# A change to a kernel

A Trainium2 kernel in raw Bass. Each change is traced through the code before it is run; then its result is given, and at the end why.

## The inputs

From the reference program:

~~~python
kernel_name = 'mk_metaformer_d4_conv_nhwc256_r2_9624d7'
~~~

The reference program's inputs, by name, type and shape:

~~~text
x: float32 [8, 32, 32, 128]
L0_conv_w1: float32 [128, 16]
L0_conv_b1: float32 [16]
L0_conv_w2: float32 [16, 128]
L0_conv_b2: float32 [128]
L0_conv_gamma: float32 [128]
L0_conv_beta: float32 [128]
L0_conv_moving_mean: float32 [128]
L0_conv_moving_var: float32 [128]
L0_ffn_gate_w: float32 [128, 8]
L0_ffn_gate_b: float32 [8]
L0_ffn_w1: float32 [8, 128, 512]
L0_ffn_b1: float32 [8, 512]
L0_ffn_w2: float32 [8, 512, 128]
L0_ffn_b2: float32 [8, 128]
L1_conv_W1: float32 [128, 32]
L1_conv_b1: float32 [32]
L1_conv_W2: float32 [32, 72]
L1_conv_b2: float32 [72]
L1_ffn_Wg: float32 [128, 8]
L1_ffn_bg: float32 [8]
L1_ffn_W1: float32 [8, 128, 512]
L1_ffn_b1: float32 [8, 512]
L1_ffn_W2: float32 [8, 512, 128]
L1_ffn_b2: float32 [8, 128]
L2_conv_base_weight: float32 [128, 128]
L2_conv_spline_weight: float32 [128, 128, 9]
L2_conv_spline_scaler: float32 [128, 128]
L2_conv_bn_base_gamma: float32 [128]
L2_conv_bn_base_beta: float32 [128]
L2_conv_bn_base_mean: float32 [128]
L2_conv_bn_base_var: float32 [128]
L2_conv_bn_spline_gamma: float32 [128]
L2_conv_bn_spline_beta: float32 [128]
L2_conv_bn_spline_mean: float32 [128]
L2_conv_bn_spline_var: float32 [128]
L2_ffn_gate_w: float32 [128, 8]
L2_ffn_gate_b: float32 [8]
L2_ffn_W1: float32 [8, 128, 256]
L2_ffn_b1: float32 [8, 256]
L2_ffn_W2: float32 [8, 256, 128]
L2_ffn_b2: float32 [8, 128]
L3_conv_W: float32 [128, 128]
L3_ffn_gate_w: float32 [128, 16]
L3_ffn_gate_b: float32 [16]
L3_ffn_w1: float32 [16, 128, 256]
L3_ffn_w2: float32 [16, 128, 256]
L3_ffn_w3: float32 [16, 256, 128]
~~~

## The kernel

This version passes the check below. Parts that the changes do not touch are left out, as marked.

~~~python
from contextlib import ExitStack
import numpy as np
import concourse.bass as bass
from concourse import mybir
ALU = mybir.AluOpType
ACT = mybir.ActivationFunctionType
AX = mybir.AxisListType
F32 = mybir.dt.float32
BF16 = mybir.dt.bfloat16
I32 = mybir.dt.int32
P = 128
C = 128
B, HH, WW = 8, 32, 32
IMG = HH * WW
N = B * IMG
NT = N // P
TPB = IMG // P
# ... lines 18 to 23 left out
FFN = [
    dict(E=8, F=512, K=1, over_chosen=False, act=ACT.Relu, gated=False, capacity=1280, guard=True),
# ... lines 26 to 32 left out
        self.base = 0
class Chain:
    def __init__(self, eng, sem, before):
        self.eng, self.sem, self.before, self.n = eng, sem, before, 0
    def note(self, ins):
        self.n += 1
        ins.then_inc(self.sem.h, 1)
    def settle(self):
        self.eng.wait_ge(self.sem.h, self.before + self.n)
    def link(self, ins):
        self.note(ins)
        self.settle()
# ... lines 45 to 66 left out
class Core:
    def __init__(self, nc, ctx, ins, out):
# ... lines 69 to 74 left out
        self.ch = sb("channel_major", [P, B * 34 * 34])
        self.rows0 = sb("rows_first_choice", [P, NT, ROW])
        self.rows1 = sb("rows_second_choice", [P, NT, ROW])
        self.wts = sb("expert_weights", [P, 12288])
        self.ps = ctx.enter_context(nc.psum_tensor("psum", [P, 8, BANK], F32))
# ... lines 80 to 93 left out
        self.eps3, self.eps5, self.eps6, self.eps7 = (self.eps[:, j:j + 1] for j in range(4))
# ... lines 95 to 164 left out
def finish_stats(dve, k, ch, tiles=slice(0, NT)):
# ... lines 166 to 169 left out
    ch.note(dve.tensor_tensor(var4, col(1), col(4), ALU.subtract))
# ... lines 171 to 174 left out
    ch.link(dve.scalar_tensor_tensor(out=var4, in0=spare, scalar=4.0 / C, in1=var4, op0=ALU.mult, op1=ALU.add))
def norm_mixer(k, layer):
# ... lines 177 to 185 left out
    def when(name, n):
        return s[name].h, s[name].base + n
    with ExitStack() as ctx, nc.Block() as block:
# ... lines 189 to 206 left out
        def _(dve):
            if layer == 0:
                dve.memset(k.ch[:], 0.0).then_inc(s["border_cleared"].h, 1)
            for b in range(B):
                ch = Chain(dve, s["norm_step"], s["norm_step"].base + b * per)
# ... lines 212 to 220 left out
            ch = Chain(dve, s["norm_step"], s["norm_step"].base + B * per)
# ... lines 222 to 224 left out
            dve.reciprocal(k.rstd[:], k.rstd[:]).then_inc(s["rstd_ready"].h, 1)
# ... lines 226 to 228 left out
            for b in range(B):
                for t in (b * TPB + j for j in range(TPB) if j % 4 != 3):
                    ins = dve.tensor_scalar(k.xn[:, t, :], k.x[:, t, :], k.mean[:, t:t + 1], k.rstd[:, t:t + 1],
                                            ALU.subtract, ALU.mult)
# ... lines 233 to 245 left out
        def _(act):
            act.wait_ge(*when("norm_step", B * per + STAT_OPS))
            act.activation(k.rstd[:], k.var4[:], ACT.Sqrt, bias=k.eps6, scale=0.25).then_inc(s["root_ready"].h, 1)
# ... lines 249 to 251 left out
            def normalise(b):
                for t in range(b * TPB + 3, (b + 1) * TPB, 4):
                    ins = act.activation(k.xn[:, t, :], k.x[:, t, :], ACT.Identity, scale=k.rstd[:, t:t + 1],
                                         bias=k.var4[:, t:t + 1])
                ins.then_inc(s["norm_rest"].h, 1)
            def keep(b):
# ... lines 258 to 261 left out
                else:
                    ins = act.activation(k.ch[:, b * IMG:(b + 1) * IMG], turned.rearrange("p a n -> p (a n)"), ACT.Copy)
# ... lines 264 to 289 left out
class Router:
    BANK_A, BANK_B = 6, 7
    def __init__(self, k, layer, ctx, mixed, mixed_ready, room=None, scalar_norm=False, halves=None, folded=None):
# ... lines 293 to 324 left out
        self.turned = sb("turned_rows", [P, IMG])
# ... lines 326 to 354 left out
    def when(self, name, n):
        return self.s[name].h, self.s[name].base + n
# ... lines 357 to 419 left out
    def reset(self, dve):
        k, E, lo = self.k, self.E, self.first_tiles
        ch = Chain(dve, self.s["route_reset"], self.s["route_reset"].base)
# ... lines 423 to 437 left out
    def add_half(self, dve, b, h):
        k = self.k
        ch = Chain(dve, self.s["add_step"], self.s["add_step"].base + b * self.stat_ops + h * (1 + TPB // 2))
# ... lines 441 to 447 left out
    def add(self, dve, b):
# ... lines 449 to 454 left out
        ch = Chain(dve, self.s["add_step"], self.s["add_step"].base + b * self.stat_ops)
# ... lines 456 to 467 left out
    def norm(self, dve, b):
        k, tiles = self.k, slice(b * TPB, (b + 1) * TPB)
        dve.wait_ge(*self.when("route_root", b + 1))
        dve.reciprocal(k.rstd[:, tiles], k.rstd[:, tiles]).then_inc(self.s["route_rstd"].h, 1)
        dve.wait_ge(*self.when("route_rstd", b + 1))
        for t in range(b * TPB, (b + 1) * TPB):
            ins = dve.tensor_scalar(k.rows0[:, t, 0:C], k.x[:, t, :], k.mean[:, t:t + 1], k.rstd[:, t:t + 1],
                                    ALU.subtract, ALU.mult)
        ins.then_inc(self.s["rows_ready"].h, 1)
        self.address(dve, b)
    def invert(self, dve, b):
        k, tiles = self.k, slice(b * TPB, (b + 1) * TPB)
        dve.wait_ge(*self.when("route_root", b + 1))
        dve.reciprocal(k.rstd[:, tiles], k.rstd[:, tiles]).then_inc(self.s["route_rstd"].h, 1)
# ... lines 482 to 490 left out
    def choose(self, dve, b):
        k, E, K = self.k, self.E, self.K
        lg, lg2, oh, top, ex, msk = self.lg, self.lg2, self.oh, self.top, self.ex, self.msk
        ch = Chain(dve, self.s["choose_step"], self.s["choose_step"].base + b * self.choose_ops)
# ... lines 495 to 507 left out
        if K == 2:
# ... lines 509 to 512 left out
            ch.note(dve.tensor_tensor(ex[:, :, E], top[:, 2, :], top[:, 0, :], ALU.subtract))
        else:
            dve.tensor_copy(msk[:, 0:TPB, :], oh[0][:]).then_inc(self.s["chosen"].h, 1)
        ch.note(dve.tensor_tensor(ex[:, :, 0:E], lg[:], self.over_e(top[:, 0, :]), ALU.subtract))
        assert ch.n == self.choose_ops, ch.n
    def place(self, dve, b):
# ... lines 519 to 521 left out
        ch = Chain(dve, self.s["place_step"], self.s["place_step"].base + b * self.place_ops)
# ... lines 523 to 539 left out
        ch.link(dve.reciprocal(w0, wsum[:, 0, :]))
# ... lines 541 to 555 left out
        ch.note(dve.scalar_tensor_tensor(out=self.seg_tmp[:, 0, 0:n], in0=here, scalar=mine, in1=self.seg_step[:, 0:n],
                                         op0=ALU.is_le, op1=ALU.mult, accum_out=tile))
        ch.link(dve.scalar_tensor_tensor(out=self.seg_tmp[:, 1, 0:n], in0=here, scalar=mine, in1=jumps,
                                         op0=ALU.is_le, op1=ALU.mult, accum_out=row))
# ... lines 560 to 562 left out
    def plan_first(self, dve):
        k, E = self.k, self.E
        whole = self.seg_len[:, 0:E]
        ch = Chain(dve, self.s["plan_step"], self.s["plan_step"].base)
# ... lines 567 to 574 left out
    def plan_second(self, dve):
        k, E, n = self.k, self.E, 2 * self.E
        whole, start, jump = self.seg_len[:, 0:E], self.seg_start, self.seg_jump
        ch = Chain(dve, self.s["plan_step"], self.s["plan_step"].base + self.plan_ops)
# ... lines 579 to 586 left out
        ch.note(dve.tensor_tensor(self.seg_len[:, E:n], self.ntf[:], whole, ALU.subtract))
        ch.link(dve.scalar_tensor_tensor(out=start[:, E:n], in0=whole, scalar=float(P), in1=start[:, 0:E], op0=ALU.mult,
                                         op1=ALU.add))
        ch.note(dve.tensor_tensor_scan(self.seg_end[:], self.seg_ones[:], self.seg_len[:], 0.0, ALU.mult, ALU.add))
        ch.link(dve.tensor_tensor(jump[:], start[:, 1:n + 1], start[:, 0:n], ALU.subtract))
        ch.link(dve.scalar_tensor_tensor(out=jump[:], in0=self.seg_len[:], scalar=float(-P), in1=jump[:], op0=ALU.mult,
                                         op1=ALU.add))
# ... lines 594 to 601 left out
    def root(self, act, b):
        k, tiles = self.k, slice(b * TPB, (b + 1) * TPB)
        act.wait_ge(*self.when("add_step", (b + 1) * self.stat_ops))
        act.activation(k.rstd[:, tiles], k.var4[:, tiles], ACT.Sqrt, bias=k.eps5,
                       scale=0.25).then_inc(self.s["route_root"].h, 1)
    def normalise(self, act, b):
        k = self.k
        act.wait_ge(*self.when("route_rstd", 2 * b + 2))
        for t in range(b * TPB, (b + 1) * TPB):
            ins = act.activation(k.rows0[:, t, 0:C], k.x[:, t, :], ACT.Identity, scale=k.rstd[:, t:t + 1],
                                 bias=k.var4[:, t:t + 1])
# ... lines 613 to 666 left out
def expert_weight_loads(k, layer):
    f = FFN[layer]
    E, F = f["E"], f["F"]
    _, _, w1, b1, w2, b2 = ffn_inputs(k, layer)
# ... lines 671 to 675 left out
    return [(first[:, :, 0:F], w1.rearrange("e c f -> c e f")),
            (first[:, :, F:2 * F], b1.rearrange("e c f -> c e f")),
# ... lines 678 to 692 left out
class Experts:
    PSX, PSH, PSY = 0, 2, 4
    HB = 4
    def __init__(self, k, layer, ctx, route):
# ... lines 697 to 703 left out
        self.b1, self.b2 = (None, None) if f["gated"] else (ffn_inputs(k, layer)[3], ffn_inputs(k, layer)[5])
# ... lines 705 to 726 left out
        if self.b2 is not None:
            self.b2rows, self.wb = room(0, E, C), room(0, 4, C)
            self.bcol = ctx.enter_context(nc.sbuf_tensor(f"bias_columns_{layer}", [P, E * J], F32))
    def when(self, name, n):
        return self.s[name].h, self.s[name].base + n
# ... lines 732 to 752 left out
    def sync_early(self, sp):
        if self.b1 is not None:
            sp.dma_start(self.bcol[:], self.b1.rearrange("e (j h) -> h (e j)", h=P),
# ... lines 756 to 837 left out
    def scalar(self, act):
# ... lines 839 to 845 left out
        def activate(t, u):
# ... lines 847 to 857 left out
            for j in range(self.J):
                cols = slice(j * P, (j + 1) * P)
                ins = act.activation(self.hs[:, u % self.HB, cols], k.ps[:, self.PSH + u % 2, cols], f["act"],
                                     bias=self.bcol[:, bass.ds(e * self.J + j, 1)])
# ... lines 862 to 889 left out
    def vector(self, dve):
# ... lines 891 to 919 left out
        def guard(t, u):
            clamped, odd, nan = (self.gm[:, 2 * j:2 * j + 2, :] for j in range(3))
            y, zeros = self.ys[:, u:u + 2, :], k.zeros[:].unsqueeze(1).to_broadcast([P, 2, C])
            ch = Chain(dve, self.s["guard_step"], self.s["guard_step"].base + t * 3)
            dve.wait_ge(*self.when("y_read", t + 2))
            ch.note(dve.tensor_scalar(clamped, y, 1e4, -1e4, ALU.min, ALU.max))
            ch.note(dve.scalar_tensor_tensor(out=odd, in0=y, scalar=0.0, in1=zeros, op0=ALU.mult, op1=ALU.not_equal))
            ch.note(dve.tensor_tensor(nan, y, y, ALU.not_equal))
            ch.settle()
            ch.note(dve.tensor_copy(self.carry[:, 0:1], k.zeros[:, 0:1]))
            ch.link(dve.copy_predicated(y, odd.bitcast(I32), clamped))
            ch.note(dve.tensor_copy(self.carry[:, 1:2], k.zeros[:, 0:1]))
            dve.copy_predicated(y, nan.bitcast(I32), zeros).then_inc(self.s["y_guarded"].h, 2)
            assert ch.n == 6
        add, norm, choose, place, plan = self.tail["dve"]
        def step(t, u, last):
            at = t if isinstance(t, int) else -1
            if not last and self.vector_copies:
                copy_weights(t + 1, (u + 1) % RING)
            if not last:
                copy_rows(t + 1, (u + 1) % RING)
            if at == add:
                route.add(dve, B - 1)
            if at == norm:
                (route.invert if route.scalar_norm else route.norm)(dve, B - 1)
            if at == choose:
                route.choose(dve, B - 1)
            if at == place:
                route.place(dve, B - 1)
            if at == plan:
                route.plan_second(dve)
            if self.gated:
                gate(t, u)
            if past(t, 2):
                scale(t - 2, (u - 2) % RING)
                if self.guard and u % 2:
                    guard(t - 3, (u - 3) % RING)
        dve.wait_ge(*route.when("table_loaded", 32))
        dve.wait_ge(self.s_row[0].h, self.s_row[0].base + 16)
        if self.vector_copies:
            self.weights_here(dve)
            copy_weights(0, 0)
        copy_rows(0, 0)
        self.tiles(dve, step)
        for t in (self.T - 2, self.T - 1):
            scale(t, t % RING)
        if self.guard:
            guard(self.T - 2, (self.T - 2) % RING)
    def gpsimd(self, pool):
        k, route, T = self.k, self.route, self.T
        last = pool.to_reg(N * self.K - 1)
        start = self.tail["send"]
        for t in range(T):
            u = t % RING
            if t == start:
                route.slots_known(pool, B - 1)
            if 0 <= t - start < TPB:
                route.send_tile(pool, B - 1, t - start)
            pool.wait_ge(*self.when("y_guarded" if self.guard else "y_read", t + 1))
            pool.indirect_dma_start(
                out=k.returned[0:N * self.K, :],
                out_offset=bass.IndirectOffsetOnAxis(ap=self.rt[:, u, C:C + 1].bitcast(I32), axis=0),
                in_=self.ys[:, u, :], in_offset=None, bounds_check=last, oob_is_err=False).then_inc(self.s_out[u].h, 16)
        for u in range(RING):
            pool.wait_ge(self.s_out[u].h, self.s_out[u].base + 16 * self.uses[u])
    def done(self):
        k, T = self.k, self.T
        k.advance(x_turned=T, x_copied=T, w_copied=0 if self.vector_copies else T, hidden_ready=T, act_ready=T,
                  y_ready=T, y_read=T, weights_loaded=self.loads)
        if self.gated:
            k.advance(gated_ready=T)
        if self.guard:
            k.advance(guard_step=3 * T, y_guarded=T)
        if self.b2 is not None:
            k.advance(bias_columns=16, bias_rows=16, bias_weighted=T)
        for r in range(RING):
            self.s_row[r].base += 16 * self.uses[r]
            self.s_out[r].base += 16 * self.uses[r]
def load_columns(sp, sem, dst, vectors):
    for j, v in enumerate(vectors):
        sp.dma_start(dst[:, j:j + 1], v.rearrange("(c a) -> c a", a=1)).then_inc(sem.h, 16)
def mixer_fractal(k):
# ... lines 1002 to 1008 stand in the diff
    slope_scale = 0.1 / LN2
    norm_scale = slope_scale * float(np.sqrt(5.0) * LN2)
    ch4 = k.ch[:].rearrange("p (b h w) -> p b h w", b=B, h=34)
    inner = ch4[:, :, 1:33, 1:33]
    slope = k.flat(k.rows0).rearrange("p (b n) -> p b n", b=B)[:, :, 0:IMG]
    energy = k.mixed.rearrange("p (b n) -> p b n", b=B)
    with ExitStack() as ctx, nc.Block() as block:
        def sb(name, shape, dt=F32):
            return ctx.enter_context(nc.sbuf_tensor(name, shape, dt))
        w = k.wts[:]
        taken = 0
        def grid(rows, cols):
            nonlocal taken
            at, taken = taken, taken + rows * cols
            return w[:, at:at + rows * cols].rearrange("p (h w) -> p h w", w=cols)
        wide2, s2, wide4, s4, wide8, s8 = (grid(r, c) for r, c in ((34, 33), (33, 37), (37, 35), (35, 43), (43, 39),
                                                                   (40, 40)))
        assert taken <= 9216
        log_store = sb("logs", [P, 4 * IMG + 8 * WW])
        logs = log_store[:, 0:4 * IMG].rearrange("p (a n) -> p a n", a=4)
        wide16 = log_store[:, 3 * IMG:].rearrange("p (h w) -> p h w", w=WW)
        s16 = wide16[:, 0:HH, :]
        minus = sb("minus_identity", [P, P])
        contrast = [k.ps[:, 2 * j:2 * j + 2, :].rearrange("p a n -> p (a n)") for j in range(3)]
        sqr = [w[:, 10240:11264], w[:, 11264:12288], w[:, 9216:10240]]
        vec = sb("mix_vectors", [P, 8])
        w1 = sb("squeeze_w", [P, RED])
        w2 = sb("excite_w", [RED, P])
        b1 = sb("squeeze_b", [RED, 1])
        rng = sb("range", [P, 2, B])
        rngall = sb("range_all", [P, 2, B])
        inv = sb("range_inverse", [P, B])
        lowest = sb("lowest", [P, B])
        sums = sb("slope_sums", [P, B])
        sq = sb("squeezed", [P, B])
        hid = sb("squeeze_hidden", [RED, B])
        exc = sb("excite", [P, B])
        bn = sb("bn_scale", [P, 4])
        def fold(pe, b):
            for t in range(TPB):
                pe.matmul(k.ps[:, 6 + t // 4, (t % 4) * P:(t % 4 + 1) * P], k.ident[:], k.x[:, b * TPB + t, :],
                          start=(t % 4 == 0), stop=False, skip_group_check=True)
            pe.wait_ge(*when("mix_excited", b + 1))
            for t in range(TPB):
                pe.matmul(k.ps[:, 6 + t // 4, (t % 4) * P:(t % 4 + 1) * P], logs[:, 2 + b % 2, t * P:(t + 1) * P],
                          k.ident[:], start=False, stop=False, skip_group_check=True)
            pe.wait_ge(*when("mix_used", b + 1))
            for t in range(TPB):
                ins = pe.matmul(k.ps[:, 6 + t // 4, (t % 4) * P:(t % 4 + 1) * P], energy[:, b, t * P:(t + 1) * P], minus[:],
                                start=False, stop=True, skip_group_check=True)
            return ins
        route = Router(k, 0, ctx, None, None, room=w[:, 8192:10024], scalar_norm=True, folded=fold)
        ex = Experts(k, 0, ctx, route)
        @block.sync
        def _(sp):
            load_columns(sp, s["mix_loaded"], vec, [i["L0_conv_b2"], i["L0_conv_gamma"], i["L0_conv_beta"],
                                                    i["L0_conv_moving_mean"], i["L0_conv_moving_var"]])
            sp.dma_start(w1[:], i["L0_conv_w1"]).then_inc(s["mix_loaded"].h, 16)
            sp.dma_start(w2[:], i["L0_conv_w2"]).then_inc(s["mix_loaded"].h, 16)
            sp.dma_start(b1[:], i["L0_conv_b1"].rearrange("(c a) -> c a", a=1)).then_inc(s["mix_loaded"].h, 16)
            sp.wait_ge(*when("mix_loaded", 16 * 8))
            sp.wait_ge(*when("mix_logs", 4 * B))
            ex.sync_early(sp)
            route.load_gate(sp)
            route.load_weights(sp)
            ex.sync(sp)
        BOX = 9
        PRE = 6
        def picture(v):
            return v.rearrange("p (h w) -> p h w", w=WW)
        @block.vector
        def _(dve):
            ch = Chain(dve, s["mix_v"], s["mix_v"].base)
            dve.tensor_scalar(minus[:], k.ident[:], -1.0, None, ALU.mult).then_inc(s["mix_minus"].h, 1)
# ... lines 1083 to 1088 stand in the diff
            ch.link(dve.reciprocal(inv[:], inv[:]))
            ch.link(dve.tensor_scalar(lowest[:], rngall[:, 1, :], -1.0, None, ALU.mult))
            assert ch.n == PRE
            def make_slope(b):
                dve.wait_ge(*when("mix_squares", 5 * b + 3))
                dve.scalar_tensor_tensor(out=slope[:, b, :], in0=contrast[0], scalar=3.0, in1=slope[:, b, :], op0=ALU.mult,
                                         op1=ALU.add, accum_out=sums[:, b:b + 1]).then_inc(s["mix_sim"].h, 1)
            def make_energy(b):
                c2 = Chain(dve, s["mix_energy"], s["mix_energy"].base + b * 3)
                dve.wait_ge(*when("mix_squares", 5 * b + 4))
                c2.link(dve.tensor_tensor(sqr[0], sqr[0], sqr[1], ALU.add))
                c2.link(dve.tensor_tensor(sqr[0], sqr[0], sqr[2], ALU.add))
                dve.wait_ge(*when("mix_squares", 5 * (b + 1)))
                c2.link(dve.tensor_tensor(energy[:, b, :], sqr[0], energy[:, b, :], ALU.mult))
            for b in range(B):
                ch = Chain(dve, s["mix_v"], s["mix_v"].base + PRE + b * BOX)
                if b == 0:
                    dve.wait_ge(*when("mix_zeroed", 1))
                ch.link(dve.tensor_scalar(inner[:, b], inner[:, b], lowest[:, b:b + 1], inv[:, b:b + 1],
                                          ALU.subtract, ALU.mult))
                def across(out, src, shift):
                    cols = out.shape[2]
                    ch.link(dve.tensor_tensor(out, src[:, :, 0:cols], src[:, :, shift:shift + cols], ALU.add))
                def down(out, src, shift):
                    rows = out.shape[1]
                    ch.link(dve.tensor_tensor(out, src[:, 0:rows, :], src[:, shift:shift + rows, :], ALU.add))
                across(wide2[:, 1:33, :], ch4[:, b, 1:33, :], 1)
                if b:
                    dve.wait_ge(*when("mix_logs", 4 * b - 3))
                down(s2[:, :, 2:35], wide2, 1)
                across(wide4[:, 2:35, :], s2, 2)
                if b:
                    dve.wait_ge(*when("mix_logs", 4 * b - 2))
                down(s4[:, :, 4:39], wide4, 2)
                if b:
                    make_slope(b - 1)
                across(wide8[:, 4:39, :], s4, 4)
                if b:
                    dve.wait_ge(*when("mix_logs", 4 * b - 1))
                down(s8[:, 0:39, 0:39], wide8, 4)
                if b:
                    dve.wait_ge(*when("mix_contrast", 3 * b))
                across(wide16, s8, 8)
                down(s16, wide16, 8)
                assert ch.n == BOX
# ... lines 1134 to 1166 stand in the diff
                assert c2.n == BLEND
                dve.tensor_tensor(at, logs[:, 0, :], logs[:, 1, :], ALU.mult).then_inc(s["mix_used"].h, 1)
                if b:
                    route.place(dve, b - 1)
            ex.vector(dve)
        @block.gpsimd
        def _(pool):
            pool.wait_ge(*when("mix_range", 1))
            pool.partition_all_reduce(rngall[:].rearrange("p a b -> p (a b)"), rng[:].rearrange("p a b -> p (a b)"), P,
                                      bass.bass_isa.ReduceOp.max).then_inc(s["mix_allmax"].h, 1)
            route.send_most(pool)
            ex.gpsimd(pool)
# ... lines 1179 to 1184 stand in the diff
                if b and j == 0:
                    act.wait_ge(*when("mix_contrast", 3 * b))
                act.activation(logs[:, j, :].rearrange("p (h w) -> p h w", w=WW), views[j], ACT.Ln,
                               bias=k.eps7).then_inc(s["mix_logs"].h, 1)
            def squares(b):
                if b:
                    act.wait_ge(*when("mix_energy", 3 * b))
                for j, scale in ((1, 0.5 ** 0.5), (0, 0.5 ** 0.5), (2, 0.5)):
                    act.wait_ge(*when("mix_contrast", 3 * b + (1, 0, 2).index(j) + 1))
                    act.activation(sqr[j], contrast[j], ACT.Square, scale=scale).then_inc(s["mix_squares"].h, 1)
                    if j == 1:
                        act.activation(slope[:, b, :], contrast[1], ACT.Copy).then_inc(s["mix_squares"].h, 1)
            def square_slope(b):
                act.wait_ge(*when("mix_sim", b + 1))
                act.activation(energy[:, b, :], slope[:, b, :], ACT.Square, scale=norm_scale).then_inc(s["mix_squares"].h, 1)
            for b in range(B):
                if b:
                    squares(b - 1)
                for j in range(3):
                    log(b, j)
                if b:
                    square_slope(b - 1)
# ... lines 1207 to 1224 stand in the diff
                               bias=bn[:, 2:3]).then_inc(s["mix_sig"].h, 1)
                act.wait_ge(*when("mix_sig", 2 * b + 1))
                act.activation(slope[:, b, :], slope[:, b, :], ACT.Square, scale=norm_scale).then_inc(s["mix_sig"].h, 1)
                if b >= 2:
# ... lines 1229 to 1234 stand in the diff
                    route.keep_sum(act, b - 1)
                    route.root(act, b - 1)
# ... lines 1237 to 1242 stand in the diff
            ex.scalar(act)
        @block.tensor
        def _(pe):
            pe.wait_ge(*when("mix_minus", 1))
            plus = k.ident[:]
            terms = {1: ((plus, 2), (minus[:], 1)), 0: ((plus, 3), (minus[:], 0)),
                     2: ((plus, 3), (plus, 0), (minus[:], 2), (minus[:], 1))}
            for b in range(B):
                pe.wait_ge(*when("mix_logs", 4 * b + 3))
                if b:
                    pe.wait_ge(*when("mix_squares", 5 * b))
                    pe.wait_ge(*when("mix_sim", b))
                for n, (j, parts) in enumerate(terms.items()):
                    if n == 1:
                        pe.wait_ge(*when("mix_logs", 4 * b + 4))
                    for half in range(2):
                        for m, (weights, scale) in enumerate(parts):
                            ins = pe.matmul(k.ps[:, 2 * j + half, :], weights,
                                            logs[:, scale, half * BANK:(half + 1) * BANK],
                                            start=(m == 0), stop=(m == len(parts) - 1))
                    ins.then_inc(s["mix_contrast"].h, 1)
            pe.wait_ge(*when("mix_loaded", 16 * 8))
            pe.wait_ge(*when("mix_prep", 1))
            pe.wait_ge(*when("mix_squares", 5 * B))
            pe.matmul(k.ps[0:RED, 0, 0:B], w1[:], sq[:], start=True, stop=True).then_inc(s["mix_mm"].h, 1)
            pe.wait_ge(*when("mix_excite", 1))
            pe.matmul(k.ps[:, 1, 0:B], w2[:], hid[:], start=True, stop=True).then_inc(s["mix_mm"].h, 1)
            for b in range(B - 1):
                route.turn_back(pe, b)
                route.turn_rows(pe, b)
                route.gate(pe, b)
                route.rank(pe, b)
            ex.tensor(pe)
    ex.done()
    route.done()
def mixer_involution(k):
    nc, i = k.nc, k.ins
    RED = i["L1_conv_W1"].shape[1]
    TAPS = 9
    GROUPS = i["L1_conv_W2"].shape[1] // TAPS
    GC = C // GROUPS
    PER = 2 * TAPS
    names = ("inv_loaded", "inv_prep", "inv_bias", "inv_ones", "inv_hidden", "inv_part", "inv_rest", "inv_kernel", "inv_product",
             "inv_sum", "inv_stored")
    s = {n: k.sem(n) for n in names}
    loads = 16 * (4 * 2 + 2)
    PREP = 1 + 5 + 8 + 3 + 1
    def when(name, n):
        return s[name].h, s[name].base + n
    ch4 = k.ch[:].rearrange("p (b h w) -> p b h w", b=B, h=34)
    with ExitStack() as ctx, nc.Block() as block:
        def sb(name, shape, dt=F32):
            return ctx.enter_context(nc.sbuf_tensor(name, shape, dt))
        tail = slice(7 * TPB * ROW, 7 * TPB * ROW + 2 * BANK)
        hidden_parts = k.flat(k.rows0)[:, tail].bitcast(BF16).rearrange("p (x a n) -> p x a n", x=2, a=2)
        hid_a, hid_b = hidden_parts[:, 0], hidden_parts[:, 1]
        rest = sb("hidden_rest", [P, BANK])
        prods = [k.flat(k.rows1)[:, tail][:, 0:BANK], k.flat(k.rows1)[:, tail][:, BANK:2 * BANK]]
        used = 2 * FFN[1]["E"] * FFN[1]["F"]
        spans = k.wts[:, used:used + TAPS * C].bitcast(BF16).rearrange("p (x n) -> p x n", x=2)
        span_a, span_b = spans[:, 0], spans[:, 1]
        gather = k.wts[:, used + TAPS * C:used + 2 * TAPS * C].rearrange("p (t c) -> p t c", t=TAPS)
        left = used + 2 * TAPS * C
        mixed_first = k.wts[:, left:left + IMG]
        prods.append(k.wts[:, left + IMG:left + IMG + BANK])
        prods.append(sb("last_product", [P, BANK])[:])
        bias_row = k.flat(k.rows1)[0:1, 0:TAPS * C]
        def mixed(b):
            return mixed_first if b == 0 else k.ch[:, (b - 1) * 34 * 34:(b - 1) * 34 * 34 + IMG]
        route = Router(k, 1, ctx, mixed, lambda b: (s["inv_stored"], s["inv_stored"].base + 2 * (b + 1)))
        ex = Experts(k, 1, ctx, route)
        w1 = sb("reduce_w", [P, RED])
        w1r = sb("reduce_w_four_times", [P, 4, RED])
        w2 = sb("span_w", [P, GROUPS * TAPS])
        w2p = sb("span_w_parts", [P, 5, GROUPS * TAPS], BF16)
        b2row = sb("span_b_row", [1, GROUPS * TAPS])
        b1 = sb("reduce_b", [P, 1])
        b2 = sb("span_b", [P, TAPS])
        @block.sync
        def _(sp):
            for g in range(4):
                rows = slice(RED * g, RED * (g + 1))
                sp.dma_start(w2[rows, :], i["L1_conv_W2"]).then_inc(s["inv_loaded"].h, 16)
                sp.dma_start(b1[rows, :], i["L1_conv_b1"].rearrange("(c a) -> c a", a=1)).then_inc(s["inv_loaded"].h, 16)
# ... lines 1327 to 1393 left out
        def _(act):
            act.wait_ge(*when("inv_loaded", loads))
            def bias(b, half):
# ... lines 1397 to 1400 left out
                act.activation(hid_a[:, half, :], k.ps[:, 0, :], ACT.Identity, bias=b1[:]).then_inc(s["inv_part"].h, 1)
                act.wait_ge(*when("inv_part", 5 * h + 1))
                act.activation(hid_b[0:RED, half, :], hid_a[0:RED, half, :], ACT.Copy).then_inc(s["inv_part"].h, 1)
                act.wait_ge(*when("inv_rest", 3 * h + 1))
                act.activation(hid_b[RED:2 * RED, half, :], rest[RED:2 * RED, :], ACT.Copy).then_inc(s["inv_part"].h, 1)
                act.activation(hid_a[2 * RED:P, half, :], rest[2 * RED:P, :], ACT.Copy).then_inc(s["inv_part"].h, 1)
                act.activation(hid_b[2 * RED:3 * RED, half, :], rest[2 * RED:3 * RED, :], ACT.Copy).then_inc(s["inv_part"].h, 1)
# ... lines 1408 to 1411 left out
            bias(0, 0)
            for b in range(B):
                if b:
                    route.root(act, b - 1)
                bias(b, 1)
# ... lines 1417 to 1421 left out
                if b + 1 < B:
                    bias(b + 1, 0)
# ... lines 1424 to 1426 left out
        def _(dve):
            dve.wait_ge(*when("inv_loaded", loads))
            dve.tensor_copy(w1r[:], w1[:].unsqueeze(1).to_broadcast([P, 4, RED])).then_inc(s["inv_prep"].h, 1)
            ch = Chain(dve, s["inv_prep"], s["inv_prep"].base + 1)
            ch.link(dve.tensor_copy(w2p[:, 0, :], w2[:]))
            ch.link(dve.tensor_tensor(w2[:], w2[:], w2p[:, 0, :], ALU.subtract))
            ch.link(dve.tensor_copy(w2p[:, 1, :], w2[:]))
            ch.link(dve.tensor_tensor(w2[:], w2[:], w2p[:, 1, :], ALU.subtract))
            ch.link(dve.tensor_copy(w2p[:, 2, :], w2[:]))
            for x, parts in ((3, (0, 1, 0, 1)), (4, (2, 0, 2, 1))):
                for g, part in enumerate(parts):
                    rows = slice(RED * g, RED * (g + 1))
# ... lines 1439 to 1449 left out
            def leave(b, half):
# ... lines 1451 to 1454 left out
                dve.scalar_tensor_tensor(out=rest[:], in0=k.ps[:, 0, :], scalar=b1[:], in1=hid_a[:, half, :], op0=ALU.add,
                                         op1=ALU.subtract).then_inc(s["inv_rest"].h, 1)
            def third(b, half):
                dve.wait_ge(*when("inv_part", 5 * (2 * b + half) + 5))
                g1, g3 = slice(RED, 2 * RED), slice(3 * RED, P)
                dve.tensor_tensor(hid_b[g1, half, :], rest[g1, :], hid_b[g1, half, :], ALU.subtract).then_inc(s["inv_rest"].h, 1)
                dve.tensor_tensor(hid_b[g3, half, :], rest[g3, :], hid_a[g3, half, :], ALU.subtract).then_inc(s["inv_rest"].h, 1)
# ... lines 1462 to 1482 left out
def mixer_spline(k):
# ... lines 1484 to 1491 left out
    def when(name, n):
        return s[name].h, s[name].base + n
    with ExitStack() as ctx, nc.Block() as block:
# ... lines 1495 to 1501 left out
        vec = sb("spline_vectors", [P, 8])
        bn = sb("spline_bn", [P, 2, 4])
# ... lines 1504 to 1508 left out
        room = k.wts[:, used:used + 8 * IMG].rearrange("p (a n) -> p a n", n=IMG)
# ... lines 1510 to 1512 left out
        route = Router(k, 2, ctx, lambda b: k.ch[:, b * IMG:(b + 1) * IMG],
# ... lines 1514 to 1516 left out
        def _(sp):
            load_columns(sp, s["spl_loaded"], vec, [i[f"L2_conv_bn_{a}_{b}"] for a in ("base", "spline")
# ... lines 1519 to 1534 left out
        def _(dve):
            ch = Chain(dve, s["spl_v"], s["spl_v"].base)
# ... lines 1537 to 1544 left out
            ch.note(dve.tensor_tensor(slopes, spw[:, :, 5:9], spw[:, :, 1:5], ALU.subtract))
# ... lines 1546 to 1553 left out
            for j in range(2):
                g, bt, mn = (vec[:, 4 * j + a:4 * j + a + 1] for a in range(3))
                ch.link(dve.reciprocal(bn[:, j, 1:2], bn[:, j, 0:1]))
                ch.link(dve.tensor_tensor(bn[:, j, 1:2], bn[:, j, 1:2], g, ALU.mult))
                ch.link(dve.tensor_tensor(bn[:, j, 2:3], bn[:, j, 1:2], mn, ALU.mult))
                ch.link(dve.tensor_tensor(bn[:, j, 2:3], bt, bn[:, j, 2:3], ALU.subtract))
            ch.note(dve.scalar_tensor_tensor(out=level[:, 0:1], in0=level[:, 0:1], scalar=bn[:, 1, 1:2], in1=bn[:, 1, 2:3],
                                             op0=ALU.mult, op1=ALU.add))
            dve.tensor_scalar(combined[:].rearrange("p t c -> p (t c)"), combined[:].rearrange("p t c -> p (t c)"),
                              bn[:, 1, 1:2], None, ALU.mult).then_inc(s["spl_combined"].h, 1)
            ch.note(dve.tensor_reduce(rng[:, 0:1], k.ch[:, 0:N], AX.X, ALU.min))
            ch.link(dve.tensor_reduce(rng[:, 1:2], k.ch[:, 0:N], AX.X, ALU.max))
            ch.link(dve.tensor_tensor(rng[:, 1:2], rng[:, 1:2], rng[:, 0:1], ALU.subtract))
            ch.link(dve.tensor_scalar(rng[:, 1:2], rng[:, 1:2], 1e-7, None, ALU.add))
            ch.note(dve.reciprocal(rng[:, 2:3], rng[:, 1:2]))
            ch.link(dve.tensor_scalar(bend[:], bend[:], rng[:, 1:2], rng[:, 0:1], ALU.mult, ALU.add))
            k.spline_pre = ch.n
            def bends(b):
                if b >= 2:
                    dve.wait_ge(*when("spl_used", b - 1))
                for j in range(BENDS):
                    dve.tensor_scalar(basis(b)[:, j, :], k.ch[:, b * IMG:(b + 1) * IMG], bend[:, j:j + 1], 0.0,
                                      ALU.subtract, ALU.max).then_inc(s["spl_basis"].h, 1)
            def add_base(b):
# ... lines 1578 to 1580 left out
                dve.scalar_tensor_tensor(out=k.ch[:, b * IMG:(b + 1) * IMG], in0=both, scalar=level[:, 1:2],
# ... lines 1582 to 1584 left out
            dve.tensor_tensor(level[:, 1:2], level[:, 0:1], k.ps[:, 0, 0:1], ALU.subtract).then_inc(s["spl_level"].h, 1)
# ... lines 1586 to 1597 left out
        def _(act):
            act.wait_ge(*when("spl_loaded", 16 * 11))
            for j in range(2):
                act.activation(bn[:, j, 0:1], vec[:, 4 * j + 3:4 * j + 4], ACT.Sqrt, bias=k.eps3).then_inc(s["spl_root"].h, 1)
# ... lines 1602 to 1606 left out
            for b in range(B):
# ... lines 1608 to 1612 left out
                act.activation(silu[:, b % 2, :], k.ps[:, 0:2, :].rearrange("p a n -> p (a n)"), ACT.Silu, scale=bn[:, 0, 1:2],
                               bias=bn[:, 0, 2:3]).then_inc(s["spl_silu"].h, 1)
# ... lines 1615 to 1619 left out
        def _(pe):
# ... lines 1621 to 1626 left out
            def half(b, h):
                return k.ch[:, b * IMG + h * BANK:b * IMG + (h + 1) * BANK]
# ... lines 1629 to 1657 left out
def mixer_attention(k):
# ... lines 1659 to 1662 left out
    def when(name, n):
        return s[name].h, s[name].base + n
# ... lines 1665 to 1668 left out
    with ExitStack() as ctx, nc.Block() as block:
# ... lines 1670 to 1673 left out
        val = k.flat(k.rows1).rearrange("p (b n) -> p b n", b=B)[:, :, 0:IMG]
# ... lines 1675 to 1695 left out
        def _(act):
# ... lines 1697 to 1700 left out
            def root(b):
                v = ssq[:, b * TPB:(b + 1) * TPB]
                act.wait_ge(*when("att_norm", 2 * b + 1))
                act.activation(v, v, ACT.Sqrt).then_inc(s["att_root"].h, 1)
            def values(b, u):
# ... lines 1706 to 1709 left out
                act.activation(xft[:, b * IMG:(b + 1) * IMG], k.ps[:, 2 * u:2 * u + 2, :].rearrange("p a n -> p (a n)"),
# ... lines 1711 to 1719 left out
            for g in range(STEPS):
# ... lines 1721 to 1723 left out
                act.activation(rel[:, g % 3, :], k.ps[:, g % 4, :], ACT.Relu).then_inc(s["att_relu"].h, 1)
# ... lines 1725 to 1727 left out
        def _(dve):
# ... lines 1729 to 1735 left out
            for b in range(B):
# ... lines 1737 to 1743 left out
                dve.reciprocal(v, v).then_inc(s["att_norm"].h, 1)
# ... lines 1745 to 1760 left out
        def _(pe):
            pe.wait_ge(*when("att_loaded", 16))
            def values(b, u):
                if past(b, 2):
                    pe.wait_ge(*when("att_copied", b - 1))
                for t in range(TPB):
                    bank, at = 4 + 2 * u + t // 4, (t % 4) * P
                    ins = pe.matmul(k.ps[:, bank, at:at + P], xft[:, bass.ds(b * IMG + t * P, P)], w[:],
# ... lines 1769 to 1778 left out
            def sim(g):
# ... lines 1780 to 1782 left out
                pe.matmul(k.ps[:, g % 4, :], xft[:, b * IMG + j * P:b * IMG + (j + 1) * P],
                          xft[:, b * IMG + h * BANK:b * IMG + (h + 1) * BANK], start=True, stop=True).then_inc(s["att_sim"].h, 1)
# ... lines 1785 to 1862 left out
~~~

## The check

Each version is built for the chip and then run in the instruction-level simulator with its race detector on. The run must end, and the outputs must be finite and agree with the reference within bounds. A version can fail by a data race, a semaphore race, a deadlock, NaN or inf, wrong values, a read of memory that it has not written, or a refusal by the build. The simulator fills memory that was never written with NaN and refuses most reads of bytes that still belong to an earlier tile.

## Change 1, to the kernel above

~~~diff
--- before.py
+++ after.py
@@ -1002,7 +1002,7 @@
     nc, i = k.nc, k.ins
     RED = i["L0_conv_w1"].shape[1]
     names = ("mix_loaded", "mix_v", "mix_range", "mix_allmax", "mix_logs", "mix_contrast", "mix_squares", "mix_energy",
-             "mix_sq1", "mix_prep", "mix_zeroed", "mix_mm", "mix_excite", "mix_sig", "mix_root", "mix_excited", "mix_sim", "mix_used", "mix_minus")
+             "mix_sq1", "mix_bn", "mix_prep", "mix_zeroed", "mix_mm", "mix_excite", "mix_sig", "mix_root", "mix_excited", "mix_sim", "mix_used", "mix_minus")
     s = {n: k.sem(n) for n in names}
     def when(name, n):
         return s[name].h, s[name].base + n
@@ -1083,6 +1083,14 @@
             ch.note(dve.tensor_reduce(rng[:, 0, :], inner, AX.XY, ALU.max))
             ch.link(dve.tensor_reduce(rng[:, 1, :], inner, AX.XY, ALU.min))
             dve.tensor_scalar(rng[:, 1, :], rng[:, 1, :], -1.0, None, ALU.mult).then_inc(s["mix_range"].h, 1)
+            bnc = Chain(dve, s["mix_bn"], s["mix_bn"].base)
+            dve.wait_ge(*when("mix_loaded", 16 * 8))
+            dve.wait_ge(*when("mix_sq1", 1))
+            bnc.link(dve.reciprocal(bn[:, 1:2], bn[:, 0:1]))
+            bnc.link(dve.tensor_tensor(bn[:, 1:2], bn[:, 1:2], vec[:, 1:2], ALU.mult))
+            bnc.link(dve.tensor_tensor(bn[:, 2:3], bn[:, 1:2], vec[:, 3:4], ALU.mult))
+            bnc.note(dve.tensor_tensor(bn[:, 2:3], vec[:, 2:3], bn[:, 2:3], ALU.subtract))
+            bnc.note(dve.tensor_scalar(bn[:, 3:4], bn[:, 1:2], slope_scale, None, ALU.mult))
             dve.wait_ge(*when("mix_allmax", 1))
             ch.link(dve.tensor_tensor(inv[:], rngall[:, 0, :], rngall[:, 1, :], ALU.add))
             ch.link(dve.tensor_scalar(inv[:], inv[:], 1e-7, None, ALU.add))
@@ -1134,33 +1142,28 @@
                 if b:
                     make_energy(b - 1)
             make_slope(B - 1)
+            dve.wait_ge(*when("mix_sim", B))
+            dve.tensor_scalar(sq[:], sums[:], slope_scale / IMG, None, ALU.mult).then_inc(s["mix_prep"].h, 1)
             make_energy(B - 1)
-            ch = Chain(dve, s["mix_prep"], s["mix_prep"].base)
-            dve.wait_ge(*when("mix_sim", B))
-            dve.wait_ge(*when("mix_loaded", 16 * 8))
-            ch.link(dve.tensor_scalar(sq[:], sums[:], slope_scale / IMG, None, ALU.mult))
-            dve.wait_ge(*when("mix_sq1", 1))
-            ch.link(dve.reciprocal(bn[:, 1:2], bn[:, 0:1]))
-            ch.link(dve.tensor_tensor(bn[:, 1:2], bn[:, 1:2], vec[:, 1:2], ALU.mult))
-            ch.link(dve.tensor_tensor(bn[:, 2:3], bn[:, 1:2], vec[:, 3:4], ALU.mult))
-            ch.link(dve.tensor_tensor(bn[:, 2:3], vec[:, 2:3], bn[:, 2:3], ALU.subtract))
-            ch.link(dve.tensor_scalar(bn[:, 3:4], bn[:, 1:2], slope_scale, None, ALU.mult))
-            dve.wait_ge(*when("mix_excite", 2))
             route.reset(dve)
             BLEND = 3
             for b in range(B):
                 at, sig = energy[:, b, :], sqr[b % 2]
                 c2 = Chain(dve, s["mix_sim"], s["mix_sim"].base + B + b * BLEND)
-                dve.wait_ge(*when("mix_excited", b + 1))
-                if b:
-                    dve.wait_ge(*when("mix_used", b))
-                c2.note(dve.tensor_tensor(logs[:, 1, :], logs[:, 2 + b % 2, :], sig, ALU.subtract))
-                if b:
+                def difference():
+                    dve.wait_ge(*when("mix_excited", b + 1))
+                    if b:
+                        dve.wait_ge(*when("mix_used", b))
+                    c2.note(dve.tensor_tensor(logs[:, 1, :], logs[:, 2 + b % 2, :], sig, ALU.subtract))
+                if b:
+                    difference()
                     route.add(dve, b - 1)
                     route.invert(dve, b - 1)
                 dve.wait_ge(*when("mix_root", 2 * b + 2))
                 c2.link(dve.reciprocal(logs[:, 0, :], at))
                 dve.wait_ge(*when("mix_sig", 2 * b + 2))
+                if b == 0:
+                    difference()
                 c2.link(dve.tensor_tensor(logs[:, 0, :], slope[:, b, :], logs[:, 0, :], ALU.mult))
                 if b:
                     route.choose(dve, b - 1)
@@ -1179,6 +1182,8 @@
         @block.scalar
         def _(act):
             views = (s2[:, 1:33, 3:35], s4[:, 2:34, 6:38], s8[:, 4:36, 4:36], s16)
+            act.wait_ge(*when("mix_loaded", 16 * 8))
+            act.activation(bn[:, 0:1], vec[:, 4:5], ACT.Sqrt, bias=k.eps3).then_inc(s["mix_sq1"].h, 1)
             act.activation(w[:, 0:taken], k.zeros[:, 0:1].to_broadcast([P, taken]), ACT.Copy).then_inc(s["mix_zeroed"].h, 1)
             def log(b, j):
                 act.wait_ge(*when("mix_v", PRE + b * BOX + 1 + 2 * (j + 1)))
@@ -1207,18 +1212,12 @@
                 log(b, 3)
             squares(B - 1)
             square_slope(B - 1)
-            act.wait_ge(*when("mix_loaded", 16 * 8))
-            act.activation(bn[:, 0:1], vec[:, 4:5], ACT.Sqrt, bias=k.eps3).then_inc(s["mix_sq1"].h, 1)
-            act.wait_ge(*when("mix_mm", 1))
-            act.activation(hid[:], k.ps[0:RED, 0, 0:B], ACT.Relu, bias=b1[:]).then_inc(s["mix_excite"].h, 1)
-            act.wait_ge(*when("mix_mm", 2))
-            act.activation(exc[:], k.ps[:, 1, 0:B], ACT.Sigmoid, bias=vec[:, 0:1]).then_inc(s["mix_excite"].h, 1)
-            act.wait_ge(*when("mix_energy", 3 * B))
-            act.wait_ge(*when("mix_prep", 6))
-            def gates(b):
+            def roots(b):
+                act.wait_ge(*when("mix_energy", 3 * (b + 1)))
                 act.activation(energy[:, b, :], energy[:, b, :], ACT.Sqrt).then_inc(s["mix_root"].h, 1)
                 act.wait_ge(*when("mix_root", 2 * b + 1))
                 act.activation(energy[:, b, :], energy[:, b, :], ACT.Identity, bias=k.eps7).then_inc(s["mix_root"].h, 1)
+            def gates(b):
                 if b >= 2:
                     act.wait_ge(*when("mix_used", b - 1))
                 act.activation(sqr[b % 2], slope[:, b, :], ACT.Sigmoid, scale=bn[:, 3:4],
@@ -1229,6 +1228,13 @@
                     act.wait_ge(*route.when("mix_turned", b - 1))
                 act.activation(picture(logs[:, 2 + b % 2, :]), inner[:, b], ACT.Copy,
                                scale=exc[:, b:b + 1]).then_inc(s["mix_excited"].h, 1)
+            roots(0)
+            act.wait_ge(*when("mix_mm", 1))
+            act.activation(hid[:], k.ps[0:RED, 0, 0:B], ACT.Relu, bias=b1[:]).then_inc(s["mix_excite"].h, 1)
+            act.wait_ge(*when("mix_bn", 5))
+            act.wait_ge(*when("mix_mm", 2))
+            act.activation(exc[:], k.ps[:, 1, 0:B], ACT.Sigmoid, bias=vec[:, 0:1]).then_inc(s["mix_excite"].h, 1)
+            act.wait_ge(*when("mix_excite", 2))
             gates(0)
             for b in range(B):
                 if b:
@@ -1237,6 +1243,7 @@
                     route.normalise(act, b - 1)
                     route.keep_rows(act, b - 1)
                 if b + 1 < B:
+                    roots(b + 1)
                     gates(b + 1)
                 if b:
                     route.exp(act, b - 1)
~~~

### Trace

1. The diff in order.
 - `names` gains `mix_bn`.
 - DVE: after `mix_range`, five operations on `bn` columns 1 to 3 counted on `mix_bn`, behind `mix_loaded` 128 and `mix_sq1` 1.
 - DVE: `sq` is made before `make_energy(B - 1)` and `mix_prep` now ends at 1. The old `bn` chain and the `mix_excite` 2 wait go. For b = 0, the subtraction into `logs[:, 1, :]` moves behind the reciprocal.
 - ACT start: waits `mix_loaded` and makes `bn[:, 0:1]`.
 - ACT tail: the waits on `mix_energy` 3*B and `mix_prep` 6 go. `gates` is split into `roots(b)`, waiting `mix_energy` 3*(b+1), and `gates(b)`.
 - ACT: `roots(0)`, then the `hid` and `exc` activations with `mix_bn` 5 and `mix_excite` 2, then `gates(0)`. `roots(b + 1)` runs before `gates(b + 1)` in the loop.

2. Can the early load wait hang? SP issues five column loads plus `w1`, `w2`, `b1`, eight times 16 = 128, before any wait of its own. ACT waits 128, writes `bn[:, 0:1]` and raises `mix_sq1`. DVE waits for both. No circle: ACT needs nothing from DVE there, and DVE has already issued `mix_range` for the pool. Closed.

3. Is each `bn` column ready under its name? Column 1 is written by the reciprocal (link, 1) and the multiply (link, 2). Column 2 is written at 3 (link) and rewritten at 4 (note), and column 3 at 5 reads the settled column 1. Three links and two notes make 5. ACT waits `when("mix_bn", 5)` before `gates(0)` reads `bn[:, 3:4]` and `bn[:, 2:3]`. `vec` columns 0 to 4 and `b1` are covered by ACT's own 128 wait. All operands are [P, 1] SBUF columns, as in the removed block. Closed by the 5 wait.

4. Does `mix_v` still count right? The two reductions give 2, and the four operations after `mix_allmax` give 6 = `PRE`. The new chain uses another semaphore, so `log`'s waits keep their values.

5. Is `sq` ordered? `make_slope(7)` raises `mix_sim` to 8, DVE waits 8, then `sq` reads `sums` and raises `mix_prep` to 1. PE waits `mix_prep` 1, never more, so the lower total does no harm. PE also waits `mix_squares` 40, so ACT has read `contrast` before bank 0 is overwritten. `make_slope(7)`, a DVE reader of banks 0 and 1, lies before `mix_prep` 1 through the wait on 8. Closed.

6. Does removing `mix_excite` 2 from DVE expose the b = 0 reciprocal? It writes `logs[:, 0, :]`, last read by PE contrast matmuls. ACT waited `mix_contrast` 24 before its last square, and the third operation of `make_energy(7)` is behind `mix_squares` 40. DVE passed that, so the PE readers are finished. The grids take 1122 + 1221 + 1295 + 1505 + 1677 + 1600 = 8420 columns, so `s8` overlaps the router room from 8192. ACT's last `s8` read is before `mix_squares` 40 as well, on a strict FIFO engine. The body of `reset` is left out, but that wait precedes it.

7. Do the reordered blend counts hold? For b = 0: reciprocal link to 9, `difference` note to 10, multiply link to 11, which waits for all three. For b = 1: difference 12, reciprocal 13, multiply 14. For b = 7 the chain starts at 8 + 21 = 29 and ends at 32. `difference` is called in its own trip, so `b`, `c2` and `sig` are current. For b = 0 it waits `mix_excited` 1, which follows the sigmoid on ACT. Closed.

8. Are the roots right? `roots(0)` waits `mix_energy` 3, first square root makes `mix_root` 1, and the Identity makes 2. `roots(7)` waits 24, with roots 15 and 16. DVE waits 2b+2. Each touches only `energy[:, b, :]`, whose DVE product is the third step of that image. Closed for `energy`.

9. What else did the `mix_energy` 3*B wait cover? `gates(b)` writes `sqr[b % 2]`, with `sqr[0]` = `w[:, 10240:11264]` and `sqr[1]` = `w[:, 11264:12288]`. `make_energy(7)` adds `sqr[1]` into `sqr[0]` (22), adds `sqr[2]` (23) and, after `mix_squares` 40, multiplies `sqr[0]` into `energy[:, 7, :]` (24). Before, 24 had to be met before any sigmoid. Now the question is whether any other chain places the sigmoid of `gates(0)` after 24.

10. ACT's waits before that sigmoid, one by one. `squares(7)` waits `mix_energy` 21, which covers only `make_energy(6)`. `square_slope(7)` waits `mix_sim` 8, which DVE raises before `make_energy(7)`. `roots(0)` waits `mix_energy` 3, already met. `mix_mm` 1 comes from PE, which waits `mix_loaded`, `mix_prep` 1 and `mix_squares` 40. `mix_bn` 5 is from the kernel's start. `mix_mm` 2 follows `mix_excite` 1 from ACT itself. `gates(0)` has no wait inside, since its `mix_used` wait needs b >= 2.

11. Could `mix_prep` 1 supply the order? In the old text `make_energy(B - 1)` with its links came before `sq`, so it would have. In the new text `sq` and its increment come before `make_energy(B - 1)`. PE can start at `mix_prep` 1 and `mix_squares` 40 with DVE's last multiply unfinished. So the ACT write `act.activation(sqr[b % 2], slope[:, b, :], ACT.Sigmoid, ...)` at b = 0 is unordered against the DVE read of `sqr[0]` in step 24, and by graph also against the writes of 22 and 23. The Trainium skill's architecture overview says engines run independently and meet only through semaphores.

12. Does the following gate repair it? `roots(1)` waits `mix_energy` 6, met long before, and `gates(1)` writes `sqr[1]`, which step 22 reads. The first wait that reaches `make_energy(7)` is `mix_used` 1 in `gates(2)`, after both writes. By duration the two square-root passes and the PE round trip probably let DVE finish first, so values may be right, but no semaphore says so.

13. Weighing: no hang, miscount or unwritten read appears in the printed lines. The missing order on `sqr[0]` and `sqr[1]` between the ACT sigmoids of images 0 and 1 and DVE's `make_energy(7)` exists on every schedule as a gap in ordering, whatever the timing. The race detector is expected to report it first.

Verdict before the run: it fails with a data race (chance of passing: 7 in 100).

### Result

The version failed with a data race.

~~~text
RaceCondition: Single-core race (core 0)
WRITE(expert_weights) without proper synchronization with prior op READ(expert_weights) which is DVE instruction #252, but this WRITE is only synchronized with DVE instructions through #249.
Prior Instruction I-1729 : DVE TensorTensor wait:S[mix_squares]>=40 out=[dt.float32@rows_second_choice_set+7168:[[8320, 128], [1, 1024]]] in=[dt.float32@expert_weights_set+10240:[[12288, 128], [1, 1024]], dt.float32@rows_second_choice_set+7168:[[8320, 128], [1, 1024]]] op=AluOpType.mult  update:S[mix_energy]++1
Current Instruction I-3795 : ACT Activation wait:S[mix_excite]>=2 out=[dt.float32@expert_weights_set+10240:[[12288, 128], [1, 1024]]] in=[dt.float32@rows_first_choice_set:[[8320, 128], [1, 1024]], dt.float32@bn_scale_set+2:[[4, 128], [1, 1]], dt.float32@bn_scale_set+3:[[4, 128], [1, 1]], 0] func=ActivationFunctionType.Sigmoid  update:S[mix_sig]++1
~~~

## Trying a fix

Steps 9 to 12 found this fault. The message's ACT write is the `gates(0)` sigmoid into `sqr[0]`, column 10240; DVE #252 is the multiply behind `mix_squares` 40, the 24th `mix_energy` increment. ACT needs that count before `gates(0)`, not before `roots(0)`.

~~~diff
--- before.py
+++ after.py
@@ -1236,4 +1236,5 @@
             act.activation(exc[:], k.ps[:, 1, 0:B], ACT.Sigmoid, bias=vec[:, 0:1]).then_inc(s["mix_excite"].h, 1)
             act.wait_ge(*when("mix_excite", 2))
+            act.wait_ge(*when("mix_energy", 3 * B))
             gates(0)
             for b in range(B):
~~~

Count 24 puts all three steps of `make_energy(7)` before both sigmoids, so `sqr[0]` and `sqr[1]` are free. DVE needs only `mix_squares` 40 there, which ACT raises earlier, so no circle forms. No count or space changes. The remaining risk is a second race behind the dropped `mix_excite` wait, since the body of `reset` is left out; the printed lines show none. Chance of passing: 88 in 100.

The patched version passed the check.

The run confirms that ordering the two sigmoids behind `mix_energy` 24 clears the check; the patched version was not run on a chip. The patch cures the fault: count 24 is the multiply that last reads `sqr[0]`, so it asks for no more there. On ACT it gives up only the overlap of the gates of images 0 and 1, and of `roots(1)` between them, with `make_energy(7)`; `roots(0)` and the `hid` and `exc` activations stay early. The printed lines show no other place to mend.

## Why change 1 failed

The rule, from the code and the message: ACT may overwrite a scratch buffer only behind a wait that covers its last DVE reader. Before change 1 the full `mix_energy` wait gave that order, and so did `make_energy(B - 1)` standing ahead of `mix_prep`.

A chip is exposed too: the Trainium skill's architecture overview calls unsynchronised access to the same memory a real hazard. Whether timing would hide it there is not run.

The trace in hindsight. The verdict of the trace was right. Steps 10 and 11 decided it, and the message confirms the `sqr[0]` pair.

Step 10 is false in "`gates(0)` has no wait inside": it waits `mix_sig` 2*0+1 = 1, but after the sigmoid, so the finding stands. From `squares(7)` on, its list "one by one" also leaves out `mix_contrast` 22 to 24, `mix_root` 1 and `mix_excite` 2, none of which reaches `make_energy(7)`.

Step 12 is false in "The first wait that reaches `make_energy(7)` is `mix_used` 1 in `gates(2)`": in loop trip 1, `route.root(act, 0)` waits earlier for `add_step`, which DVE raises after `make_energy(7)`. Both sigmoids still precede it.

Step 12's timing remark is a guess; ahead of `gates(0)`, `roots(0)` is one Sqrt pass and one Identity pass. Step 6 could not read the left-out body of `reset`; the patched version passed without the DVE wait on `mix_excite` 2. The second pair, `sqr[1]`, is not named by the message; the patched version closes it with the same wait.

To carry over. When a full-count wait is split into per-item waits or a producer's signal is moved earlier, list every scratch buffer that the old order protected, and check that a remaining wait, direct or through other engines, covers its last access before the next write.
